# A change to a kernel

A Trainium2 kernel in Tile for eight cores. Each change is traced through the code before it is run; then its result is given, and at the end why.

## The inputs

From the reference program:

~~~python
kernel_name = 'mk_decoder_preln_d1_seqx_r4_18d151'
~~~

The reference program's inputs, by name, type and shape, before any split over the cores:

~~~text
x: bfloat16 [2, 512, 256]
ctx_512: bfloat16 [2, 1024, 128]
L0_attn_Wq: bfloat16 [256, 256]
L0_attn_Wkv: bfloat16 [128, 256]
L0_attn_Wproj: bfloat16 [256, 256]
L0_xattn_Wq: bfloat16 [256, 1024]
L0_xattn_Wk: bfloat16 [128, 1024]
L0_xattn_Wv: bfloat16 [128, 1024]
L0_xattn_Wo: bfloat16 [1024, 256]
L0_xattn_bo: bfloat16 [256]
L0_ffn_gate_weight: bfloat16 [32, 256]
L0_ffn_e_score_correction_bias: bfloat16 [32]
L0_ffn_experts_gate_up: bfloat16 [32, 256, 256]
L0_ffn_experts_down: bfloat16 [32, 256, 128]
L0_ffn_shared_gate_w: bfloat16 [256, 256]
L0_ffn_shared_up_w: bfloat16 [256, 256]
L0_ffn_shared_down_w: bfloat16 [256, 256]
~~~

## The kernel

This version passes the check below.

~~~python
from contextlib import ExitStack
import numpy as np
import ml_dtypes
from concourse import bass, mybir
F32 = mybir.dt.float32
BF = mybir.dt.bfloat16
HF = mybir.dt.float16
FR = mybir.dt.float32r
ACT = mybir.ActivationFunctionType
ALU = mybir.AluOpType
AX = mybir.AxisListType
CORES = ("core_a", "core_b", "hbm")
def input_shard_spec():
    return {
        "x": ("core_a", None, None),
        "ctx_512": ("core_a", None, None),
        "L0_ffn_experts_gate_up": (CORES, None, None),
        "L0_ffn_experts_down": (CORES, None, None),
    }
def _tables():
    p = np.arange(128)
    identity = np.eye(128, dtype=np.float32)
    k, q = p[:, None], p[None, :]
    own = np.where(k <= q, 0.0, -30000.0)
    halo = np.where(k > q, 0.0, -30000.0)
    bf = np.concatenate([identity, own, halo], 1).astype(ml_dtypes.bfloat16)
    theta = 1.0 / 10000.0 ** (np.arange(0, 16, 2, dtype=np.float32) / 16)
    def cs(pos):
        f = np.outer(pos.astype(np.float32), theta)
        return (
            np.concatenate([np.cos(f), np.cos(f)], 1),
            np.concatenate([-np.sin(f), np.sin(f)], 1),
        )
    co, so = cs(p + 128)
    ch, sh = cs(p)
    cos = np.concatenate([np.tile(co, (1, 20)), np.tile(ch, (1, 4))], 1)
    sin = np.concatenate([np.tile(so, (1, 20)), np.tile(sh, (1, 4))], 1)
    hf = np.concatenate([identity, cos, sin], 1).astype(np.float16)
    valid = np.zeros((128, 4), np.float32)
    valid[:, 0] = -30000.0
    return bf, hf, valid
def kernel(tc, ins, outs):
    nc = tc.nc
    out = outs[0]
    bf_np, hf_np, valid_np = _tables()
    bf_dram = nc.inline_tensor(bf_np, name="const_bf")
    hf_dram = nc.inline_tensor(hf_np, name="const_hf")
    valid_dram = nc.inline_tensor(valid_np, name="const_valid")
    PE, DVE, ACTE = mybir.EngineType.PE, mybir.EngineType.DVE, mybir.EngineType.Activation
    def after(later, earlier, why="order"):
        tc.add_manual_dep(
            later.ins, earlier.ins.name, mybir.DependencyInfo(mybir.DependencyClass.NoSync, mybir.DependencyReason.DATA), reason=why
        )
    with (
        tc.sbuf_pool(name="sb", bufs=1) as sb,
        tc.sbuf_pool(name="wk", bufs=3) as wk,
        tc.psum_pool(name="ps", bufs=1) as ps,
        ExitStack() as es,
    ):
        def bank(tag="p", dtype=F32):
            return ps.tile([128, 512 if dtype in (F32, FR) else 1024], dtype, tag=tag, bufs={"p": 2, "t": 1, "acc": 1}[tag], name="bank_" + tag)
        def bank2(dtype=F32):
            return ps.tile([128, 2, 512 if dtype == F32 else 1024], dtype, tag="S", bufs=2, name="bank2")
        order = ExitStack()
        order.enter_context(tc.manual_schedule(engines={PE, DVE, ACTE}))
        onesb = sb.tile([128, 512], BF, name="onesb")
        nc.vector.memset(onesb[:], 1.0)
        zrow = sb.tile([1, 512], HF, name="zrow")
        nc.vector.memset(zrow[:], 0.0)
        pid = nc.vector.partition_id()
        cbf = sb.tile([128, 384], BF, name="cbf")
        nc.sync.dma_start(out=cbf[:, 0:128], in_=bf_dram[:, 0:128])
        def load(name, src, shape, eng, dtype=BF):
            t = sb.tile(shape, dtype, name=name)
            eng.dma_start(out=t[:], in_=src)
            return t
        wqn = load("wqn", ins["L0_attn_Wq"].rearrange("(c p) i -> p c i", p=128), [128, 2, 256], nc.scalar)
        wkvn = load("wkvn", ins["L0_attn_Wkv"][:, :], [128, 256], nc.sync)
        xb = load("xb", ins["x"].rearrange("b (k p) c -> p (b k) c", p=128), [128, 4, 256], nc.scalar)
        chf = sb.tile([128, 896], HF, name="chf")
        idb, ownm, halom = cbf[:, 0:128], cbf[:, 128:256], cbf[:, 256:384]
        idh, cos, sin = chf[:, 0:128], chf[:, 128:512], chf[:, 512:896]
        nc.scalar.dma_start(out=chf[:], in_=hf_dram[:, :])
        nc.sync.dma_start(out=cbf[:, 128:384], in_=bf_dram[:, 128:384])
        hball = load("hball", valid_dram[:, :], [128, 4], nc.sync, F32)
        ctx = load("ctx", ins["ctx_512"].rearrange("b (p c) d -> p (b c) d", p=128), [128, 8, 128], nc.sync)
        gun = load("gun", ins["L0_ffn_experts_gate_up"].rearrange("e (c p) h -> p e c h", p=128), [128, 4, 2, 256], nc.sync)
        dnn = load("dnn", ins["L0_ffn_experts_down"].rearrange("e (c p) i -> p e c i", p=128), [128, 4, 2, 128], nc.sync)
        wpn = load("wpn", ins["L0_attn_Wproj"].rearrange("(c p) i -> p c i", p=128), [128, 2, 256], nc.sync)
        wkn = load("wkn", ins["L0_xattn_Wk"][:, :], [128, 1024], nc.sync)
        wqx = load("wqx", ins["L0_xattn_Wq"].rearrange("(c p) i -> p c i", p=128), [128, 2, 1024], nc.sync)
        sgn = load("sgn", ins["L0_ffn_shared_gate_w"].rearrange("(c p) i -> p c i", p=128), [128, 2, 256], nc.sync)
        sun = load("sun", ins["L0_ffn_shared_up_w"].rearrange("(c p) i -> p c i", p=128), [128, 2, 256], nc.sync)
        sdn = load("sdn", ins["L0_ffn_shared_down_w"].rearrange("(c p) i -> p c i", p=128), [128, 2, 256], nc.sync)
        xoh = sb.tile([128, 2, 256], BF, name="xoh")
        xo, xh = xoh[:, 0, :], xoh[:, 1, :]
        hb = sb.tile([128, 1], F32, name="hb")
        eps = sb.tile([128, 2], F32, name="eps")
        nc.gpsimd.memset(eps[:, 0:1], 1e-5)
        nc.gpsimd.memset(eps[:, 1:2], 1e-18)
        nc.scalar.preload_act_table_set("natural_log_exp_and_others")
        idr = sb.tile([128, 128], FR, name="idr")
        nc.gpsimd.tensor_copy(out=idr[:], in_=idb)
        idr = idr[:]
        qkpad = sb.tile([128, 6, 4, 32], HF, name="qkpad")
        nc.gpsimd.memset(qkpad[:], 0.0)
        vaug = sb.tile([128, 2, 4, 17], HF, name="vaug")
        nc.gpsimd.memset(vaug[:, :, :, 16:17], 1.0)
        v = sb.tile([128, 8, 16, 65], HF, name="v")
        nc.gpsimd.memset(v[:, :, :, 64:65], 1.0)
        wv = load("wv", ins["L0_xattn_Wv"][:, :], [128, 1024], nc.gpsimd, FR)
        bo = load("bo", ins["L0_xattn_bo"][:].unsqueeze(0), [1, 256], nc.gpsimd)
        gwn = load("gwn", ins["L0_ffn_gate_weight"][:, :], [32, 256], nc.gpsimd)
        wo = load("wo", ins["L0_xattn_Wo"].rearrange("(c p) i -> p c i", p=128), [128, 8, 256], nc.gpsimd, FR)
        ebias = load("ebias", ins["L0_ffn_e_score_correction_bias"][:].partition_broadcast(128), [128, 32], nc.gpsimd)
        ebias5 = sb.tile([128, 32], F32, name="ebias5")
        nc.gpsimd.tensor_scalar(out=ebias5[:], in0=ebias[:], scalar1=0.5, scalar2=None, op0=ALU.add)
        def cp(dst, src):
            nc.vector.tensor_copy(out=dst, in_=src)
        def acp(dst, src):
            return nc.scalar.copy(out=dst, in_=src)
        def transposes(dst, blocks, eng, ident=None, tag="p", behind=None):
            pt = bank2(BF)[:, 0, :] if tag == "S" else bank(tag, {id(idh): HF, id(idr): FR}.get(id(ident), BF))
            ident = idb if ident is None else ident
            n = 0
            for s in blocks:
                w = s.shape[0]
                mm = nc.tensor.transpose(pt[:, n : n + w], s, ident[0:w, 0:w])
                if behind is not None:
                    after(mm, behind)
                n += w
            if callable(eng):
                eng(dst, pt[:, 0:n])
            else:
                for (e, lo, hi), d in zip(eng, dst):
                    e(d, pt[:, lo:hi])
        ctxT = sb.tile([128, 1024], FR, name="ctxT")
        wkT = sb.tile([128, 8, 128], FR, name="wkT")
        wpT = sb.tile([128, 2, 256], FR, name="wpT")
        mine = sb.tile([128, 4, 768], BF, name="mine")
        oall = sb.tile([128, 8, 256], BF, name="oall")
        every = sb.tile([128, 8, 4 * 768], BF, name="every")
        gwT = sb.tile([128, 2, 32], BF, name="gwT")
        shg = sb.tile([128, 2, 512], BF, name="shg")
        shd = sb.tile([128, 2, 256], BF, name="shd")
        waiting = []
        def vunit2(*units, evacuate=True):
            b = bank2()
            for j, (kc, half) in enumerate(units):
                nc.tensor.matmul(b[:, j, :], lhsT=ctxT[:, kc * 128 : kc * 128 + 128], rhs=wv[:, half * 512 : half * 512 + 512], start=True, stop=True)
            def finish():
                for j, (kc, half) in enumerate(units):
                    acp(v[:, kc, half * 8 : half * 8 + 8, 0:64], b[:, j, :].rearrange("p (h d) -> p h d", d=64))
            if evacuate:
                finish()
            else:
                waiting.append(finish)
        def vhalfunit(kc, half, eng, tag="t", behind=None):
            b = bank(tag)
            mm = nc.tensor.matmul(b[:], lhsT=ctxT[:, kc * 128 : kc * 128 + 128], rhs=wv[:, half * 512 : half * 512 + 512], start=True, stop=True)
            if behind is not None:
                after(mm, behind)
            eng(v[:, kc, half * 8 : half * 8 + 8, 0:64], b[:].rearrange("p (h d) -> p h d", d=64))
        def ctx_t(eng, tag):
            transposes(ctxT[:], [ctx[:, c, :] for c in range(8)], eng, tag=tag)
        def mine_gu(e, eng, tag):
            transposes(
                mine[:, e : e + 2, 0:512],
                [gun[:, e + i, f, c * 128 : c * 128 + 128] for i in range(2) for c in range(2) for f in range(2)],
                lambda d, s: eng(d, s.rearrange("p (e f) -> p e f", e=2)),
                tag=tag,
            )
        def mine_dn(eng, tag):
            transposes(
                mine[:, :, 512:768],
                [dnn[:, e, c, :] for e in range(4) for c in range(2)],
                lambda d, s: eng(d, s.rearrange("p (e f) -> p e f", e=4)),
                tag=tag,
            )
        def wk_t(eng, tag):
            transposes(wkT[:].rearrange("p c f -> p (c f)"), [wkn[:, c * 128 : c * 128 + 128] for c in range(8)], eng, tag=tag)
        def wp_t(eng, tag):
            transposes(wpT[:].rearrange("p c f -> p (c f)"), [wpn[:, o, c * 128 : c * 128 + 128] for c in range(2) for o in range(2)], eng, tag=tag)
        def gw_t(eng, tag):
            transposes(gwT[:].rearrange("p c f -> p (c f)"), [gwn[:, c * 128 : c * 128 + 128] for c in range(2)], eng, tag=tag)
        def shg_t(eng, tag, behind):
            transposes(
                shg[:].rearrange("p s f -> p (s f)"), [w[:, s, c * 128 : c * 128 + 128] for s in range(2) for c in range(2) for w in (sgn, sun)], eng, tag=tag, behind=behind
            )
        def shd_t(eng, tag, behind):
            transposes(shd[:].rearrange("p s f -> p (s f)"), [sdn[:, o, s * 128 : s * 128 + 128] for s in range(2) for o in range(2)], eng, tag=tag, behind=behind)
        kept = {}
        def held(shape, dtype, name):
            if name not in kept:
                kept[name] = sb.tile(shape, dtype, name=name)
            return kept[name]
        def stats(src, name):
            n = len(src)
            mv = held([128, n, 2], F32, name + "mv")
            st = held([128, n, 6], F32, name + "st")
            for i in range(n):
                nc.vector.bn_stats(out=st[:, i, :], in_=src[i])
            for i in range(n):
                nc.vector.bn_aggr(out=mv[:, i, :], in_=st[:, i, :])
            return mv
        warmer = bank("acc")
        def warm(n, to):
            for _ in range(n):
                nc.tensor.matmul(to[:], lhsT=onesb[:, 0:128], rhs=onesb[:], start=True, stop=True)
        warm(6, warmer)
        wqkvT = sb.tile([128, 2, 384], BF, name="wqkvT")
        wt = bank("p", BF)
        for c in range(2):
            for i, w in enumerate((wqn[:, 0], wqn[:, 1], wkvn[:])):
                nc.tensor.transpose(wt[:, c * 384 + i * 128 : c * 384 + i * 128 + 128], w[:, c * 128 : c * 128 + 128], idb)
        acp(wqkvT[:].rearrange("p c f -> p (c f)"), wt[:, 0:768])
        blk = pid % 4
        cp(xoh[:, 0:1, :], xb[:, bass.ds(blk, 1), :])
        cp(xoh[:, 1:2, :], xb[:, bass.ds((pid + 3) % 4, 1), :])
        xT0 = sb.tile([128, 2, 2, 128], BF, name="xT0")
        xt = bank("p", BF)
        for i, t in enumerate((xo, xh)):
            for c in range(2):
                nc.tensor.transpose(xt[:, i * 256 + c * 128 : i * 256 + c * 128 + 128], t[:, c * 128 : c * 128 + 128], idb)
        cp(xT0[:].rearrange("p i c t -> p (i c t)"), xt[:, 0:512])
        sums = bank("t")
        for c in range(2):
            nc.tensor.matmul(sums[0:1, 0:256], lhsT=onesb[:, 0:1], rhs=xT0[:, :, c, :], start=c == 0, stop=c == 1)
        mrow = sb.tile([1, 256], HF, name="mrow")
        nc.vector.tensor_scalar(out=mrow[:], in0=sums[0:1, 0:256], scalar1=-1.0 / 256.0, scalar2=None, op0=ALU.mult)
        csum_p = bank("p")
        for c in range(2):
            nc.tensor.matmul(csum_p[0:1, 0:384], lhsT=onesb[:, 0:1], rhs=wqkvT[:, c, :], start=c == 0, stop=c == 1)
        csum = sb.tile([1, 384], HF, name="csum")
        acp(csum[:], csum_p[0:1, 0:384])
        qkv = bank("p")
        parts = ((0, 320, 0, 0), (320, 384, 1, 256), (384, 448, 0, 320), (448, 512, 1, 320))
        nc.tensor.matmul(qkv[:], lhsT=zrow[:, 0:128], rhs=zrow[:], start=True, stop=False)
        for lo, hi, i, w0 in parts:
            for c in range(2):
                nc.tensor.matmul(qkv[:, lo:hi], lhsT=xT0[:, i, c, :], rhs=wqkvT[:, c, w0 : w0 + hi - lo], start=False, stop=False)
        for n, (lo, hi, i, w0) in enumerate(parts):
            nc.tensor.matmul(qkv[:, lo:hi], lhsT=mrow[:, i * 128 : i * 128 + 128], rhs=csum[:, w0 : w0 + hi - lo], start=False, stop=n == 3)
        mv = stats([xo, xh], "l1")
        lnrs = sb.tile([128, 4, 2], F32, name="lnrs")
        nc.scalar.activation(out=lnrs[:, 0, :], in_=mv[:, :, 1], func=ACT.Ln, bias=eps[:, 0:1])
        nc.scalar.activation(out=lnrs[:, 1, :], in_=lnrs[:, 0, :], func=ACT.Exp, scale=0.5)
        nc.scalar.activation(out=lnrs[:, 2, :], in_=lnrs[:, 0, :], func=ACT.Exp, scale=-0.5)
        sd, rs1 = lnrs[:, 1, :], lnrs[:, 2, :]
        epsd = sb.tile([128, 24], F32, name="epsd")
        for lo, hi, b in ((0, 20, 0), (20, 24, 1)):
            nc.vector.tensor_scalar(out=epsd[:, lo:hi], in0=sd[:, b : b + 1].to_broadcast([128, hi - lo]), scalar1=1e-6, scalar2=None, op0=ALU.mult)
        nc.vector.tensor_copy(out=hb[:], in_=hball[:, bass.ds(blk, 1)])
        t1 = sb.tile([128, 24, 16], HF, name="t1")
        t2 = sb.tile([128, 24, 16], HF, name="t2")
        qk3 = sb.tile([128, 24, 16], HF, name="qk3")
        cos3, sin3 = (a.rearrange("p (h d) -> p h d", d=16) for a in (cos, sin))
        sq = sb.tile([128, 384], F32, name="sq")
        nc.scalar.square(out=sq[:], in_=qkv[:, 0:384])
        ss = sb.tile([128, 24], F32, name="ss")
        acp(qk3[:].rearrange("p h d -> p (h d)"), qkv[:, 0:384])
        nc.vector.reduce_sum(out=ss[:], in_=sq[:].rearrange("p (h d) -> p h d", d=16), axis=AX.X)
        nc.scalar.activation(out=ss[:], in_=ss[:], func=ACT.Ln, bias=eps[:, 1:2])
        nc.scalar.activation(out=ss[:], in_=ss[:], func=ACT.Exp, scale=0.5)
        nc.vector.tensor_mul(out=t1[:], in0=qk3[:], in1=cos3)
        nc.vector.tensor_mul(out=t2[:, :, 0:8], in0=qk3[:, :, 8:16], in1=sin3[:, :, 0:8])
        nc.vector.tensor_mul(out=t2[:, :, 8:16], in0=qk3[:, :, 0:8], in1=sin3[:, :, 8:16])
        nc.vector.tensor_add(out=t1[:], in0=t1[:], in1=t2[:])
        nc.vector.tensor_add(out=ss[:], in0=ss[:], in1=epsd[:])
        rn = sb.tile([128, 24], HF, name="rn")
        with nc.allow_low_precision("norms scale fp16 operands"):
            nc.vector.reciprocal(out=rn[:], in_=ss[:])
        nc.vector.tensor_mul(
            out=qkpad[:, 0:4, :, 0:16].rearrange("p r g d -> p g r d"),
            in0=t1[:, 0:16, :].rearrange("p (g r) d -> p g r d", r=4),
            in1=rn[:, 0:16].rearrange("p (g r) -> p g r", r=4).unsqueeze(3).to_broadcast([128, 4, 4, 16]),
        )
        nc.vector.tensor_mul(
            out=qkpad[:, 4:6, :, 0:16].rearrange("p b g d -> p (b g) d"),
            in0=t1[:, 16:24, :],
            in1=rn[:, 16:24].unsqueeze(2).to_broadcast([128, 8, 16]),
        )
        for b in range(2):
            nc.scalar.activation(
                out=vaug[:, b, :, 0:16], in_=qkv[:, 384 + 64 * b : 448 + 64 * b].rearrange("p (g d) -> p g d", d=16), func=ACT.Copy, scale=rs1[:, b : b + 1]
            )
        qkT = sb.tile([128, 768], HF, name="qkT")
        P1 = sb.tile([128, 2, 4, 512], HF, tag="PA", name="P1")
        def mask(s, b):
            m = (ownm, halom)[b].unsqueeze(1).to_broadcast([128, 4, 128])
            for j in range(2):
                nc.tensor.matmul(s[j][:] if isinstance(s, list) else s[:, j, :], lhsT=idb, rhs=m, start=True, stop=False)
            return s
        def score1(s, b, gp):
            bias = 0.0 if b == 0 else hb[:, 0:1]
            for j in range(2):
                g = gp * 2 + j
                nc.tensor.matmul(
                    s[j][:] if isinstance(s, list) else s[:, j, :],
                    lhsT=qkT[32 * g : 32 * g + 16, 512 + b * 128 : 640 + b * 128],
                    rhs=qkT[32 * g : 32 * g + 16, 0:512],
                    start=False,
                    stop=True,
                )
            if isinstance(s, list):
                for j in range(2):
                    nc.scalar.activation(out=P1[:, b, gp * 2 + j, :], in_=s[j][:], func=ACT.Exp, scale=0.25, bias=bias)
            else:
                nc.scalar.activation(out=P1[:, b, gp * 2 : gp * 2 + 2, :], in_=s[:], func=ACT.Exp, scale=0.25, bias=bias)
        def attend(y, b, gp):
            if b == 0 and gp == 0:
                nc.tensor.matmul(y[:, 0:272], lhsT=zrow[:, 0:128], rhs=zrow[:, 0:272], start=True, stop=False)
            for h in range(gp * 8, gp * 8 + 8):
                g, r = h // 4, h % 4
                nc.tensor.matmul(
                    y[:, h * 17 : h * 17 + 17],
                    lhsT=P1[:, b, g, r * 128 : r * 128 + 128],
                    rhs=vaug[:, b, g, :],
                    start=False,
                    stop=b == 1 and h == 15,
                )
        m0 = mask(bank2(), 0)
        m1 = mask(bank2(), 1)
        ctx_t(acp, "t")
        warm(4, warmer)
        vhalfunit(0, 0, acp, "t")
        transposes(qkT[:], [qkpad[:, j, :, :].rearrange("p g d -> p (g d)") for j in range(6)], cp, idh)
        warm(2, warmer)
        score1(m0, 0, 0)
        score1(m1, 1, 0)
        m2 = mask([bank("p"), bank("p")], 0)
        score1(m2, 0, 1)
        vhalfunit(1, 0, cp, "t")
        y = bank("acc")
        attend(y, 0, 0)
        m3 = mask(bank2(), 1)
        score1(m3, 1, 1)
        vhalfunit(2, 0, cp, "t")
        attend(y, 1, 0)
        attend(y, 0, 1)
        vunit2((3, 0), (4, 0), evacuate=False)
        attend(y, 1, 1)
        wp_t(acp, "t")
        rl = sb.tile([128, 32], F32, name="rl")
        l1 = rl[:, 0:16]
        yn = sb.tile([128, 256], FR, name="yn")
        yT = sb.tile([128, 256], FR, name="yT")
        x1 = sb.tile([128, 256], F32, name="x1")
        def project(y, *between):
            y3 = y[:, 0:272].rearrange("p (h d) -> p h d", d=17)
            nc.vector.reciprocal(out=l1, in_=y3[:, :, 16])
            nc.vector.tensor_mul(
                out=yn[:].rearrange("p (h d) -> p h d", d=16), in0=y3[:, :, 0:16], in1=l1.unsqueeze(2).to_broadcast([128, 16, 16])
            )
            transposes(yT[:], [yn[:, c * 128 : c * 128 + 128] for c in range(2)], cp, idr)
            for f in between[0:1]:
                f()
            pr = bank("p")
            for c in range(2):
                nc.tensor.matmul(pr[:, 0:256], lhsT=yT[:, c * 128 : c * 128 + 128], rhs=wpT[:, c, :], start=c == 0, stop=c == 1)
            for f in between[1:2]:
                f()
            nc.vector.tensor_add(out=x1[:], in0=pr[:, 0:256], in1=xo)
        waiting.pop()()
        acc = bank("acc")
        project(y, lambda: vunit2((5, 0), (6, 0)), lambda: vhalfunit(7, 0, acp, "t"))
        rs = sb.tile([128, 2], F32, name="rs")
        xn2 = sb.tile([128, 256], HF, name="xn2")
        xn2T = sb.tile([128, 256], HF, name="xn2T")
        def normalise2(*between):
            mv = stats([x1[:]], "l2")
            nc.scalar.activation(out=rs[:, 0:1], in_=mv[:, 0, 1:2], func=ACT.Ln, bias=eps[:, 0:1])
            nc.scalar.activation(out=rs[:, 1:2], in_=rs[:, 0:1], func=ACT.Exp, scale=-0.5)
            nc.vector.tensor_scalar(out=xn2[:], in0=x1[:], scalar1=mv[:, 0, 0:1], scalar2=rs[:, 1:2], op0=ALU.subtract, op1=ALU.mult)
            for f in between:
                f()
            transposes(xn2T[:], [xn2[:, c * 128 : c * 128 + 128] for c in range(2)], cp, idh)
        normalise2(lambda: wk_t(acp, "p"), lambda: mine_gu(0, acp, "S"))
        vunit2((0, 1), (1, 1))
        qT = sb.tile([128, 8, 128], FR, name="qT")
        qx = sb.tile([128, 16, 128], FR, name="qx")
        def query(hp0, n, e):
            b = bank("p")
            for i in range(n):
                hp = hp0 + i
                for c in range(2):
                    nc.tensor.matmul(
                        b[:, i * 128 : i * 128 + 128], lhsT=wqx[:, c, hp * 128 : hp * 128 + 128], rhs=xn2T[:, c * 128 : c * 128 + 128], start=c == 0, stop=c == 1
                    )
            e(qT[:, hp0 : hp0 + n, :].rearrange("p h t -> p (h t)"), b[:, 0 : n * 128])
        query(0, 2, cp)
        query(2, 4, lambda d, t: waiting.append(lambda: acp(d, t)))
        P2 = [sb.tile([128, 8, 4, 128], HF, tag=("PB", "PA")[i], name=f"P2_{i}") for i in range(2)]
        o2 = sb.tile([128, 16, 64], FR, name="o2")
        oT = sb.tile([128, 8, 128], FR, name="oT")
        l2 = rl[:, 16:32]
        def absorb(G, ea, eb, tags="pp"):
            for odd, e in ((0, ea), (1, eb)):
                b = bank(tags[odd])
                for i in range(2):
                    hp = G * 2 + i
                    nc.tensor.matmul(
                        b[:, i * 128 : i * 128 + 128], lhsT=wkT[64 * odd : 64 * odd + 64, hp, :], rhs=qT[64 * odd : 64 * odd + 64, hp, :], start=True, stop=True
                    )
                e(qx[:, G * 4 + odd * 2 : G * 4 + odd * 2 + 2, :].rearrange("p h t -> p (h t)"), b[:, 0:256])
        def scores(G, j):
            s = bank2()
            for i in range(2):
                k0 = (j * 2 + i) * 128
                nc.tensor.matmul(
                    s[:, i, :], lhsT=ctxT[:, k0 : k0 + 128], rhs=qx[:, G * 4 : G * 4 + 4, :].rearrange("p h t -> p (h t)"), start=True, stop=True
                )
            return nc.scalar.activation(
                out=P2[G % 2][:, 2 * j : 2 * j + 2].rearrange("p k h t -> p k (h t)"), in_=s[:], func=ACT.Exp, scale=0.125, bias=0.0
            )
        slots = (0, 2, 1, 3)
        def pv(G, b, hs):
            for i in hs:
                for kc in range(8):
                    nc.tensor.matmul(
                        b[:, slots[i] * 65 : slots[i] * 65 + 65], lhsT=P2[G % 2][:, kc, i, :], rhs=v[:, kc, G * 4 + slots[i], :], start=kc == 0, stop=kc == 7
                    )
        def pv_by_keys(G, b, kcs):
            if 0 in kcs:
                nc.tensor.matmul(b[:, 0:260], lhsT=zrow[:, 0:128], rhs=zrow[:, 0:260], start=True, stop=False)
            for kc in kcs:
                for i in range(4):
                    nc.tensor.matmul(
                        b[:, slots[i] * 65 : slots[i] * 65 + 65],
                        lhsT=P2[G % 2][:, kc, i, :],
                        rhs=v[:, kc, G * 4 + slots[i], :],
                        start=False,
                        stop=kc == 7 and i == 3,
                    )
        def finish_group(G, b, acc):
            p3 = b[:, 0:260].rearrange("p (h d) -> p h d", d=65)
            nc.vector.reciprocal(out=l2[:, G * 4 : G * 4 + 4], in_=p3[:, :, 64])
            nc.vector.tensor_mul(
                out=o2[:, G * 4 : G * 4 + 4, :], in0=p3[:, :, 0:64], in1=l2[:, G * 4 : G * 4 + 4].unsqueeze(2).to_broadcast([128, 4, 64])
            )
            transposes(
                oT[:, G * 2 : G * 2 + 2, :].rearrange("p h t -> p (h t)"),
                [o2[:, 2 * hp : 2 * hp + 2, :].rearrange("p h d -> p (h d)") for hp in (G * 2, G * 2 + 1)],
                cp,
                idr,
                tag="t",
            )
            for hp in (G * 2, G * 2 + 1):
                mm = nc.tensor.matmul(acc[:, 0:256], lhsT=oT[:, hp, :], rhs=wo[:, hp, :], start=False, stop=hp == 7)
            return mm
        absorb(0, cp, acp, "pt")
        waiting.pop()()
        nc.tensor.matmul(acc[:, 0:256], lhsT=onesb[0:1, 0:128], rhs=bo[:], start=True, stop=False)
        order.close()
        fillers = {}
        for n in range(6):
            fillers[1 + n // 4, n % 4] = [(n + 2, 1)]
        for G in range(4):
            pb = None
            for j in range(4):
                ex = scores(G, j)
                for unit in fillers.get((G, j), ()):
                    vhalfunit(*unit, cp, behind=ex)
                if j == 1 and G < 3:
                    absorb(G + 1, cp, cp)
                if G == 1 and j == 0:
                    query(6, 2, cp)
                if G == 0 and j == 1:
                    mine_gu(2, cp, "t")
                if G == 0 and j == 2:
                    mine_dn(cp, "t")
                    cc = es.enter_context(tc.collective(replica_groups=[list(range(8))], shared_outs=[every[:], oall[:]], sems=2))
                    inc = cc.remote_dma_broadcast_einops(every[:], mine[:].rearrange("p e f -> p (e f)"), remote_sem=cc.sems[0], repeat="R p f -> S p R f")
                    cc.wait_inc(cc.sems[0], inc, acquire=[every[:]])
                if G:
                    if j == 0:
                        pb = bank("p")
                    pv(G - 1, pb, [j])
            if G:
                finish_group(G - 1, pb, acc)
        pb = bank("p")
        for j in range(4):
            pv_by_keys(3, pb, (2 * j, 2 * j + 1))
        last = finish_group(3, pb, acc)
        gw_t(acp, "t")
        x2 = sb.tile([128, 256], F32, name="x2")
        nc.vector.tensor_add(out=x2[:], in0=acc[:, 0:256], in1=x1[:])
        def moe(first=False):
            mv = stats([x2[:]], "l3")
            nc.scalar.activation(out=rs[:, 0:1], in_=mv[:, 0, 1:2], func=ACT.Ln, bias=eps[:, 0:1])
            rsqrt = nc.scalar.activation(out=rs[:, 1:2], in_=rs[:, 0:1], func=ACT.Exp, scale=-0.5)
            acc = bank("acc")
            warm(4, acc)
            dummy = held([128, 1], F32, "dummy")
            loaded = nc.scalar.activation(out=dummy[:], in_=rs[:, 1:2], func=ACT.Silu)
            if first:
                shg_t(lambda d, t: after(acp(d, t), loaded), "S", last)
                shd_t(lambda d, t: after(acp(d, t), loaded), "t", last)
            rs3 = rs[:, 1:2]
            xhl = held([128, 2, 256], HF, "xhl")
            xf = held([128, 256], F32, "xf")
            for d in (xhl[:, 0, :], xf[:]):
                nc.vector.tensor_scalar(out=d, in0=x2[:], scalar1=mv[:, 0, 0:1], scalar2=rs3, op0=ALU.subtract, op1=ALU.mult)
            xT = held([128, 2, 2, 128], HF, "xT")
            lo = []
            def gate_up(gu, e0, n, fs):
                for f in fs:
                    for i in range(n):
                        e = e0 + i
                        w = every[:, e // 4, (e % 4) * 768 : (e % 4) * 768 + 512] if e < 32 else shg[:, e - 32, :]
                        for c in range(2):
                            mm = nc.tensor.matmul(
                                gu[:, f, i * 128 : i * 128 + 128],
                                lhsT=w[:, c * 256 + f * 128 : c * 256 + f * 128 + 128],
                                rhs=xT[:, 0, c, :],
                                start=c == 0,
                                stop=c == 1,
                            )
                return mm
            ahead = None
            for i in range(2):
                if i:
                    gu0 = bank2()
                    ahead = gate_up(gu0, 0, 4, (0,))
                    after(nc.vector.tensor_sub(out=xhl[:, 1, :], in0=xf[:], in1=xhl[:, 0, :]), lo[0])
                transposes(
                    xT[:, i].rearrange("p c t -> p (c t)"),
                    [xhl[:, i, c * 128 : c * 128 + 128] for c in range(2)],
                    lambda d, t: lo.append(nc.vector.tensor_copy(out=d, in_=t)),
                    idh,
                    behind=ahead,
                )
            lg = bank()
            for n in range(4):
                nc.tensor.matmul(lg[:, 0:32], lhsT=xT[:, n // 2, n % 2, :], rhs=gwT[:, n % 2, :], start=n == 0, stop=n == 3)
            sc = held([128, 32], F32, "sc")
            nc.scalar.activation(out=sc[:], in_=lg[:, 0:32], func=ACT.Tanh, scale=0.5)
            sfc = held([128, 32], F32, "sfc")
            nc.vector.scalar_tensor_tensor(out=sfc[:], in0=sc[:], scalar=0.5, in1=ebias5[:], op0=ALU.mult, op1=ALU.add)
            nc.gpsimd.tensor_scalar(out=sc[:], in0=sc[:], scalar1=0.5, scalar2=0.5, op0=ALU.mult, op1=ALU.add)
            gs = held([128, 8], F32, "gs")
            nc.vector.reduce_max(out=gs[:], in_=sfc[:].rearrange("p (g e) -> p g e", e=4), axis=AX.X)
            top = held([128, 2, 8], F32, "top")
            nc.vector.max(out=top[:, 0, :], in_=gs[:])
            nc.vector.scalar_tensor_tensor(
                out=sfc[:].rearrange("p (g e) -> p g e", e=4),
                in0=gs[:].unsqueeze(2).to_broadcast([128, 8, 4]),
                scalar=top[:, 0, 3:4],
                in1=sfc[:].rearrange("p (g e) -> p g e", e=4),
                op0=ALU.is_ge,
                op1=ALU.mult,
            )
            nc.vector.max(out=top[:, 1, :], in_=sfc[:])
            cw = held([128, 32], F32, "cw")
            wsum = held([128, 1], F32, "wsum")
            nc.vector.scalar_tensor_tensor(out=cw[:], in0=sfc[:], scalar=top[:, 1, 5:6], in1=sc[:], op0=ALU.is_ge, op1=ALU.mult, accum_out=wsum[:])
            nc.vector.tensor_scalar(out=wsum[:], in0=wsum[:], scalar1=1e-20, scalar2=0.4, op0=ALU.add, op1=ALU.mult)
            ch = held([128, 32], HF, "ch")
            nc.vector.reciprocal(out=wsum[:], in_=wsum[:])
            gate_last = nc.vector.tensor_scalar(out=ch[:], in0=cw[:], scalar1=wsum[:, 0:1], scalar2=None, op0=ALU.mult)
            def weights(e0, n):
                cbp = bank()
                for i in range(n):
                    nc.tensor.matmul(cbp[:, i * 128 : i * 128 + 128], lhsT=ch[:, e0 + i : e0 + i + 1].to_broadcast([128, 128]), rhs=idh, start=True, stop=True)
                cb = wk.tile([128, 512], HF, name="cb")
                nc.scalar.copy(out=cb[:], in_=cbp[:])
                return cb[:]
            ne = 34
            for e0 in range(0, ne, 4):
                n = min(4, ne - e0)
                cb = weights(e0, n) if 12 <= e0 < 32 else None
                gu = bank2() if e0 else gu0
                gate_up(gu, e0, n, (0, 1) if e0 else (1,))
                sg = wk.tile([128, 512], HF, name="sg")
                nc.scalar.activation(out=sg[:, 0 : n * 128], in_=gu[:, 0, 0 : n * 128], func=ACT.Silu)
                hm = wk.tile([128, 512], HF, name="hm")
                if e0 < 12:
                    us = wk.tile([128, 512], HF, name="us")
                    nc.scalar.copy(out=us[:], in_=gu[:, 1, :])
                    um = nc.vector.tensor_mul(out=hm[:], in0=us[:], in1=sg[:])
                else:
                    um = nc.vector.tensor_mul(out=hm[:, 0 : n * 128], in0=gu[:, 1, 0 : n * 128], in1=sg[:, 0 : n * 128])
                after(um, gate_last)
                if e0 < 32:
                    if cb is None:
                        cb = weights(e0, n)
                    hc = wk.tile([128, 512], HF, name="hc")
                    nc.vector.tensor_mul(out=hc[:], in0=hm[:], in1=cb)
                else:
                    hc = hm
                for i in range(n):
                    e = e0 + i
                    w = every[:, e // 4, (e % 4) * 768 + 512 : (e % 4) * 768 + 768] if e < 32 else shd[:, e - 32, :]
                    nc.tensor.matmul(acc[:, 0:256], lhsT=hc[:, i * 128 : i * 128 + 128], rhs=w, start=e == 0, stop=e == ne - 1)
            o = held([128, 256], BF, "o")
            nc.vector.tensor_add(out=o[:], in0=acc[:, 0:256], in1=x2[:])
            return gate_last
        gated = moe(first=True)
        good = sb.tile([128, 32], F32, name="good")
        count = sb.tile([128, 1], F32, name="count")
        countb = sb.tile([128, 1], BF, name="countb")
        verdict = sb.tile([1, 1], mybir.dt.int32, name="verdict")
        inside = nc.vector.tensor_scalar(out=good[:], in0=rl[:], scalar1=1.0 / 60000.0, scalar2=None, op0=ALU.is_ge)
        after(inside, gated)
        nc.vector.scalar_tensor_tensor(out=good[:], in0=rl[:], scalar=2.0, in1=good[:], op0=ALU.is_le, op1=ALU.mult, accum_out=count[:])
        cp(countb[:], count[:])
        total = bank("t")
        nc.tensor.matmul(total[0:1, 0:1], lhsT=countb[:], rhs=onesb[:, 0:1], start=True, stop=True)
        cp(verdict[:], total[0:1, 0:1])
        flag = nc.values_load(verdict[0:1, 0:1], engines=[PE, DVE, ACTE, mybir.EngineType.Pool], min_val=0, max_val=4096)
        def exact():
            scratch = P2[0][:].rearrange("p k h t -> p (k h t)")
            prob, probT = scratch[:, 0:1024], scratch[:, 1024:2048]
            top = held([128, 1], F32, "rowmax")
            y = bank("acc")
            for h in range(16):
                g, r = h // 4, h % 4
                s = bank("p")
                for b, m in enumerate((ownm, halom)):
                    nc.tensor.matmul(s[:, b * 128 : b * 128 + 128], lhsT=m, rhs=idb, start=True, stop=False)
                    nc.tensor.matmul(
                        s[:, b * 128 : b * 128 + 128],
                        lhsT=qkT[32 * g : 32 * g + 16, r * 128 : r * 128 + 128],
                        rhs=qkT[32 * g : 32 * g + 16, 512 + b * 128 : 640 + b * 128],
                        start=False,
                        stop=True,
                    )
                cp(sq[:, 0:128], s[:, 0:128])
                nc.vector.tensor_scalar(out=sq[:, 128:256], in0=s[:, 128:256], scalar1=hb[:, 0:1], scalar2=None, op0=ALU.add)
                nc.vector.reduce_max(out=top[:], in_=sq[:, 0:256], axis=AX.X)
                nc.vector.tensor_scalar(out=top[:], in0=top[:], scalar1=-0.25, scalar2=None, op0=ALU.mult)
                nc.scalar.activation(out=prob[:, 0:256], in_=sq[:, 0:256], func=ACT.Exp, scale=0.25, bias=top[:, 0:1])
                transposes(probT[:, 0:256], [prob[:, b * 128 : b * 128 + 128] for b in range(2)], cp, idh, tag="t")
                for b in range(2):
                    nc.tensor.matmul(
                        y[:, h * 17 : h * 17 + 17], lhsT=probT[:, b * 128 : b * 128 + 128], rhs=vaug[:, b, g, :], start=b == 0, stop=b == 1
                    )
            project(y)
            normalise2()
            for hp0 in (0, 4):
                query(hp0, 4, acp)
            acc = bank("acc")
            nc.tensor.matmul(acc[:, 0:256], lhsT=onesb[0:1, 0:128], rhs=bo[:], start=True, stop=False)
            for G in range(4):
                absorb(G, cp, cp)
                pb = bank("p")
                for i in range(4):
                    s = bank2()
                    for j in range(2):
                        nc.tensor.matmul(s[:, j, :], lhsT=qx[:, G * 4 + i, :], rhs=ctxT[:, j * 512 : j * 512 + 512], start=True, stop=True)
                    flat = s[:].rearrange("p j k -> p (j k)")
                    nc.vector.reduce_max(out=top[:], in_=flat, axis=AX.X)
                    nc.vector.tensor_scalar(out=top[:], in0=top[:], scalar1=-0.125, scalar2=None, op0=ALU.mult)
                    nc.scalar.activation(out=prob, in_=flat, func=ACT.Exp, scale=0.125, bias=top[:, 0:1])
                    transposes(probT, [prob[:, kc * 128 : kc * 128 + 128] for kc in range(8)], cp, idh, tag="t")
                    for kc in range(8):
                        nc.tensor.matmul(
                            pb[:, slots[i] * 65 : slots[i] * 65 + 65],
                            lhsT=probT[:, kc * 128 : kc * 128 + 128],
                            rhs=v[:, kc, G * 4 + slots[i], :],
                            start=kc == 0,
                            stop=kc == 7,
                        )
                finish_group(G, pb, acc)
            nc.vector.tensor_add(out=x2[:], in0=acc[:, 0:256], in1=x1[:])
            moe()
        with tc.If(flag < 4096):
            exact()
        inc = cc.remote_dma_broadcast_einops(oall[:], kept["o"][:], remote_sem=cc.sems[1], repeat="R p f -> S p R f")
        cc.wait_inc(cc.sems[1], inc, acquire=[oall[:]])
        es.pop_all().close()
        nc.sync.dma_start(out=out.rearrange("b t c -> (b t) c").rearrange("(r p) c -> p r c", p=128), in_=oall[:])
~~~

## The check

Each version is built for the chip and then run in the instruction-level simulator with its race detector on. The run must end, and the outputs must be finite and agree with the reference within bounds. A version can fail by a data race, a semaphore race, a deadlock, NaN or inf, wrong values, a read of memory that it has not written, or a refusal by the build. The simulator fills memory that was never written with NaN and refuses most reads of bytes that still belong to an earlier tile. Tile gives a tile its slot at its first write; tiles of one tag take their slots in the order in which the code first writes them, while other ready work may be reordered; a deadlock over slots is found when the kernel is built. The race detector takes semaphore waits and drains, with what follows from them, as order. Queue order serves between TensorE's matmuls and transposes, except in the row-tile case below; on another engine it does not order a compute instruction's write after an earlier compute instruction's read, whatever the distance. It also counts as data races, when nothing orders them, two engines on one PSUM bank and 32-partition quadrant, reads included; two matmuls from different row tiles of one tiling mode into one bank and quadrant; and two Pool instructions in which different Q7 cores both read or both write the same 16 partitions, the cores being counted from each operand's start partition. A wait on an engine's compute instruction covers its earlier compute instructions. Most reads of SBUF or PSUM bytes last written under another tensor's name are refused, padding included.

## Change 1, to the kernel above

~~~diff
--- before.py
+++ after.py
@@ -2,6 +2,8 @@
 import numpy as np
 import ml_dtypes
 from concourse import bass, mybir
+from concourse.libnrt import PhysicalAddress
+from concourse.replica_groups import get_dma_mask_from_physical, logical_to_physical_core_id
 F32 = mybir.dt.float32
 BF = mybir.dt.bfloat16
 HF = mybir.dt.float16
@@ -666,7 +668,25 @@
             moe()
         with tc.If(flag < 4096):
             exact()
-        inc = cc.remote_dma_broadcast_einops(oall[:], kept["o"][:], remote_sem=cc.sems[1], repeat="R p f -> S p R f")
-        cc.wait_inc(cc.sems[1], inc, acquire=[oall[:]])
+        o = kept["o"]
+        rows = out.rearrange("b t c -> (b t) c").rearrange("(r p) c -> p r c", p=128)
+        nc.scalar.dma_start(out=rows[:, 0, :], in_=o[:])
+        for arm in tc.SwitchCoreId([mybir.EngineType.Pool], n=256):
+            rank = arm.logical % 8
+            lead = arm.logical - rank
+            here = [logical_to_physical_core_id(lead + r, arm.node_id_4, trn_type="TRN2") for r in range(8)]
+            if rank:
+                to = PhysicalAddress.from_phys(here[0], node_id=arm.node_id_4)
+                cc.remote_dma(
+                    oall[:, rank, :],
+                    o[:],
+                    remote_sem=cc.sems[1],
+                    pid=to.pnc,
+                    routing_id=to.rid,
+                    dma_engine_mask=get_dma_mask_from_physical(here[rank], here[0]),
+                )
+            else:
+                total = sum(bin(get_dma_mask_from_physical(h, here[0])).count("1") for h in here[1:])
+                cc.wait_inc(cc.sems[1], total, acquire=[oall[:]])
         es.pop_all().close()
-        nc.sync.dma_start(out=out.rearrange("b t c -> (b t) c").rearrange("(r p) c -> p r c", p=128), in_=oall[:])
+        nc.sync.dma_start(out=rows[:, 1:8, :], in_=oall[:, 1:8, :])
~~~

### Trace

1. The diff, hunk by hunk.
 - Imports: `PhysicalAddress`, `get_dma_mask_from_physical` and `logical_to_physical_core_id`; no buffers are touched.
 - Tail, removed: the broadcast of `kept["o"]` into `oall` on all eight cores with `cc.sems[1]`, the wait that every core ran, and the single output DMA of all of `oall`.
 - Tail, added: a `nc.scalar` DMA of `o` to `rows[:, 0, :]`; a Pool switch over core ids whose arms either send `o` to rank 0's `oall[:, rank, :]` or wait on `cc.sems[1]`; a last `nc.sync` DMA of `oall[:, 1:8, :]` to `rows[:, 1:8, :]`.
 - No PSUM bank, pool tag or tile shape changes. `oall` stays [128, 8, 256] BF.

2. Shapes. `o` is `held([128, 256], BF, "o")`. `rows` is `(r p) c -> p r c` with p=128, so r runs over 8 blocks and `rows[:, 0, :]` is [128, 256]. `oall[:, rank, :]` is [128, 256] and `oall[:, 1:8, :]` is [128, 7, 256], as is `rows[:, 1:8, :]`. All match, the dtype on chip is BF throughout, and each SBUF operand takes its partitions from dim 0. The output dtype was already fed from BF `oall`. These transfers are in bounds.

3. Is `o` complete when ACT's DMA and Pool's remote DMA read it? Its writer is `nc.vector.tensor_add(out=o[:], ...)`, in `moe(first=True)` and again under `tc.If(flag < 4096)` inside `exact()`. Both reads name the same tile after that block, so Tile records the dependency on the vector writes. Two DMA reads of `o` do not conflict with each other. The DMA from the scalar queue goes through hardware descriptor generation with no cast and no accumulate, which the Trainium skill's DMA page allows for ACT. Nothing later writes `o`.

4. Do the two output DMAs overlap? Block 0 goes to r = 0 and the other to r = 1..7. Their DRAM rows are disjoint, so no order between them is needed.

5. The semaphore on rank 0. The senders are ranks 1 to 7, each with one `cc.remote_dma` under `dma_engine_mask=get_dma_mask_from_physical(here[rank], here[0])`. The wait is for `sum(bin(get_dma_mask_from_physical(h, here[0])).count("1") for h in here[1:])`. With `lead = arm.logical - rank`, sender and receiver build the same `here`, so the seven masks are the same on both sides. The target is one per engine in each mask, which agrees with the Trainium skill's DMA page: each participating engine posts a +1 after its own data. The exact amount that `remote_dma` posts is in a library whose lines are left out. If it is one per engine, only the full sum meets the wait, and no smaller set of senders can. `cc.sems[0]` belongs to the expert broadcast and is not shared with this one.

6. Does rank 0's own block need a wait? Rank 0 never sends to itself; its block goes out of `o` directly, and the last DMA skips `oall[:, 0, :]`. On rank 0, then, blocks 1 to 7 are each written by one peer: rank 1 writes block 1, rank 4 writes block 4, rank 7 writes block 7. `acquire=[oall[:]]` puts the wait before the `nc.sync` read. Rank 0's output is complete.

7. Who writes `oall` on ranks 1 to 7? Take rank 3. Its arm runs `cc.remote_dma(oall[:, rank, :], o[:], ..., pid=to.pnc, routing_id=to.rid, ...)` with `to` built from `here[0]`. The bytes land in block 3 of core 0's `oall`, not in core 3's. Does any peer send to core 3? Every arm with `rank` nonzero targets `here[0]`, and the `else` arm sends nothing. So nobody writes core 3's `oall`. Earlier in the kernel the tile appears only in `sb.tile([128, 8, 256], BF, name="oall")` and in `shared_outs=[every[:], oall[:]]`; neither is a store of data. No memset covers it.

8. Does rank 3 read it all the same? The last line, `nc.sync.dma_start(out=rows[:, 1:8, :], in_=oall[:, 1:8, :])`, stands after `es.pop_all().close()` and outside the arm loop. It is under no condition on the rank, so cores 1 to 7 run it too. Each reads 128 partitions × 7 × 512 bytes that nothing on that core or any peer wrote. Before the change, the broadcast from all eight cores filled each core's eight blocks, and every core ran the wait; both went with the removed lines.

9. Could that read be of old but finite data? `oall` is in the `bufs=1` pool under its own name and tag, with no earlier tile shown in its slot. The bytes are therefore the simulator's NaN fill. No timing changes this, as no write exists on any schedule.

10. Values on the other cores. Rank 3 also stores its own block in `rows[:, 0, :]`, where block 0 of the result belongs to core 0. If each core's output is compared, those rows are wrong and rows 1 to 7 are NaN. Which cores' outputs are compared is not in the printed lines; the check does count a read of unwritten memory as a failure in itself.

11. Can the switch hang? Ranks 1 to 7 do not wait on `cc.sems[1]`, and rank 0 waits only on senders that depend on nothing from rank 0 beyond the collective's readiness and the first broadcast. No cycle appears.

12. Weighing. The transfer into rank 0 is consistent in shape, index and count. The fault is on the seven other cores: the unconditional final DMA takes seven blocks of `oall` that no write reaches, on every schedule. That read comes before any comparison of values, and the misplaced block 0 ranks after it. The forecast is a read of never-written memory. The remaining doubt is whether those cores' copies of NaN are caught at the read, at the output, or not compared at all.

Verdict before the run: it reads memory that it has not written, or goes out of bounds (chance of passing: 25 in 100).

### Result

The version read memory that it had not written, or went out of bounds.

~~~text
concourse.bass_interp.WorkerFailure: Worker process crashed during simulation: 2 (exit code 1), 3 (exit code 1), 4 (exit code 1), 5 (exit code 1), 6 (exit code 1), 7 (exit code 1), 8 (exit code 1)
Worker 2 raised RuntimeError: Attempt to read data for sbuf tensor oall_172 (id: 40) accessed memory that's uninitialized
(The other workers' errors are in this exception's `raised`, and on stderr.)
~~~

## Trying a fix

Steps 7 and 8 found this fault: workers 2 to 8 fit ranks 1 to 7, and `oall_172` is the source of the final unconditional `nc.sync` DMA. The load of blocks 1 to 7 must belong to rank 0's arm, the only one that receives them.

~~~diff
--- before.py
+++ after.py
@@ -689,4 +689,4 @@
                 total = sum(bin(get_dma_mask_from_physical(h, here[0])).count("1") for h in here[1:])
                 cc.wait_inc(cc.sems[1], total, acquire=[oall[:]])
+                nc.gpsimd.dma_start(out=rows[:, 1:8, :], in_=oall[:, 1:8, :])
         es.pop_all().close()
-        nc.sync.dma_start(out=rows[:, 1:8, :], in_=oall[:, 1:8, :])
~~~

Ranks 1 to 7 no longer read `oall`. In rank 0's arm the DMA sits on Pool, the switch's only engine, and as a reader of the acquired buffer it waits for that arm's count. The copy neither casts nor touches PSUM. The remaining risks are an ordinary DMA inside the switch, the total the senders really post, and a check that compares outputs of cores 1 to 7, whose rows 1 to 7 now stay unwritten. Chance of passing: 72 in 100.

The patched version passed the check.

The run confirms that the check passes once only rank 0's arm reads `oall`; the patched version was not run on a chip. The patch cures the fault and keeps the gather, but moves the transfer to Pool's software-generated queue. Ranks 1 to 7 still store `o` in `rows[:, 0, :]`, which could move into the same arm. The cause's "load of blocks 1 to 7" is a store to `rows`.

## Why change 1 failed

The deciding rule is the check's: a DMA's read of SBUF bytes never written fails. A wait is no writer: the join pads the other arms' count up to rank 0's total, so after it a read on ranks 1 to 7 is released with no data behind it.

Before the change the whole-`oall` read was safe because the broadcast pushed all eight blocks to every core, and the read of `oall`, named in `acquire=`, waited for their count.

On a chip the read would, by the code, only copy leftover bytes into those cores' own output, and rank 0's result does not use them.

The trace in hindsight. Steps 7 and 8 decided it, and their account of who writes and who reads `oall` holds.

Step 11, "Ranks 1 to 7 do not wait on `cc.sems[1]`", is false for the failing version: their final read follows the join and waits for the largest announced count. In the patched version no read of `oall` follows the join.

Step 8, "every core ran the wait", and step 1, "the wait that every core ran", are false: `cc.wait_inc` executes nothing by default; the later read of `oall` waits for the count. The same holds of the arm that step 1 says would "wait on `cc.sems[1]`": it only declares the count.

Step 5's amount per send rested on a left-out library line.

Step 12's doubt is settled: the crash came at the read, before any comparison. Step 10's is settled by the patched version, which passed with the misplaced block 0 still in it and with blocks 1 to 7 of `rows` unwritten on ranks 1 to 7, so neither fails this check.

To carry over. When an all-cores broadcast becomes a gather to one core, check every later read of the destination on the cores that no longer receive: a read left outside the rank switch needs a write of those bytes on every core that runs it, made locally or by a peer, or has to be limited to the receiver, as in its arm.
